# Padding of the per-expert token lists moved from data-dependent tail stores to one broadcast store per batch

A Trainium2 kernel in raw Bass, reviewed for correctness before it was run.

## The reference

~~~python
import numpy as np
import jax
import jax.numpy as jnp
def _softmax(x, axis=-1):
    return jax.nn.softmax(x, axis=axis)
def _gelu(x):
    return jax.nn.gelu(x, approximate=True)
def _silu(x):
    return jax.nn.silu(x)
def _sigmoid(x):
    return jax.nn.sigmoid(x)
def _layernorm(x, axis=-1, eps=1e-05):
    m = jnp.mean(x, axis=axis, keepdims=True)
    v = jnp.var(x, axis=axis, keepdims=True)
    return (x - m) / jnp.sqrt(v + eps)
def _scatter_add(tgt, idx, src, axis=0):
    return tgt.at[idx].add(src)
def _segment_sum(src, seg, n):
    return jax.ops.segment_sum(src, seg, n)
kernel_name = 'mk_flamingo_gated_d1_seqx_r4_055dad'
def setup_inputs(seed: int=0):
    np.random.seed(seed)
    _w = jnp.asarray
    def _rec_inputs():
        import jax
        import jax.numpy as jnp
        _rk = jax.random.key(seed)
        x = -0.0002928 + 1 * jax.random.normal(jax.random.fold_in(_rk, 1), (8, 512, 256), jnp.float32)
        _lenS = 512 - jax.random.randint(jax.random.fold_in(_rk, 7), (8,), 0, max(1, 512 // 4) + 1, jnp.int32)
        _lenS2 = 1024 - jax.random.randint(jax.random.fold_in(_rk, 8), (8,), 0, max(1, 1024 // 4) + 1, jnp.int32)
        _ctx_1024P = jax.random.normal(jax.random.fold_in(_rk, 11), (8, 16, 256), jnp.float32)
        _ctx_1024c = jax.random.dirichlet(jax.random.fold_in(_rk, 511), 0.3 * jnp.ones((16,), jnp.float32), (8, 1024))
        _ctx_1024t = jnp.einsum('bsk,bkd->bsd', _ctx_1024c, _ctx_1024P)
        _ctx_1024t = _ctx_1024t * jax.lax.rsqrt(jnp.mean(jnp.square(_ctx_1024t)) + 1e-12) * 0.953939
        ctx_1024 = -1.52775e-05 + 0.999936 * (_ctx_1024t + 0.3 * jax.random.normal(jax.random.fold_in(_rk, 611), (8, 1024, 256), jnp.float32))
        _g = jax.random.normal(jax.random.fold_in(_rk, 9001), (2, 1), jnp.float32)
        _g = jnp.sign(_g) * jnp.maximum(jnp.abs(_g), 1.0) + (_g == 0) * 1.0
        g_xattn = _g[0]
        g_ffn = _g[1]
        return (x, ctx_1024, g_xattn, g_ffn)
    x, ctx_1024, g_xattn, g_ffn = _rec_inputs()
    def _L0_xattn_setup():
        import jax, jax.numpy as jnp
        import numpy as np
        DIM = 256
        NUM_HEADS = 8
        HEAD_DIM = 64
        INNER = NUM_HEADS * HEAD_DIM
        key = jax.random.key(seed)
        ks = jax.random.split(key, 7)
        B, N, M = (8, 128, 1024)
        x = jax.random.normal(ks[0], (B, N, DIM), dtype=jnp.float32)
        context = jax.random.normal(ks[1], (B, M, DIM), dtype=jnp.float32)
        s_in = 1.0 / np.sqrt(DIM)
        s_inner = 1.0 / np.sqrt(INNER)
        Wq = jax.random.normal(ks[2], (DIM, INNER), dtype=jnp.float32) * s_in
        Wk = jax.random.normal(ks[3], (DIM, INNER), dtype=jnp.float32) * s_in
        Wv = jax.random.normal(ks[4], (DIM, INNER), dtype=jnp.float32) * s_in
        Wo = jax.random.normal(ks[5], (INNER, DIM), dtype=jnp.float32) * s_inner
        bo = jax.random.normal(ks[6], (DIM,), dtype=jnp.float32) * 0.01
        return {'x': x, 'context': context, 'Wq': Wq, 'Wk': Wk, 'Wv': Wv, 'Wo': Wo, 'bo': bo}
    _L0_xattn_all = _L0_xattn_setup()
    _L0_xattn_in = {k: v for k, v in _L0_xattn_all.items() if k in ('Wq', 'Wk', 'Wv', 'Wo', 'bo')}
    del _L0_xattn_all
    def _L0_ffn_setup():
        import jax, jax.numpy as jnp
        import numpy as np
        import math
        DMODEL = 256
        DFF = 1024
        NUM_EXPERTS = 8
        TOPK = 2
        CAP_FACTOR = 1.25
        EPS = 1.1920929e-07
        def _trunc_normal(key, shape, fan_in, scale=1.0):
            std = scale * (1.0 / fan_in) ** 0.5
            return jax.random.truncated_normal(key, -2.0, 2.0, shape, jnp.float32) * std
        key = jax.random.key(seed)
        ks = jax.random.split(key, 5)
        return {'x': jax.random.normal(ks[0], (2, 512, DMODEL), jnp.float32), 'router_weight': _trunc_normal(ks[1], (NUM_EXPERTS, DMODEL), DMODEL), 'ff_pre_act_weight': _trunc_normal(ks[2], (NUM_EXPERTS, DFF, DMODEL), DMODEL), 'gate_weight': _trunc_normal(ks[3], (NUM_EXPERTS, DFF, DMODEL), DMODEL), 'ff_post_act_weight': _trunc_normal(ks[4], (NUM_EXPERTS, DMODEL, DFF), DFF)}
    _L0_ffn_all = _L0_ffn_setup()
    _L0_ffn_in = {k: v for k, v in _L0_ffn_all.items() if k in ('router_weight', 'ff_pre_act_weight', 'gate_weight', 'ff_post_act_weight')}
    del _L0_ffn_all
    return {'x': x, 'ctx_1024': ctx_1024, 'g_xattn': g_xattn, 'g_ffn': g_ffn, 'L0_xattn_Wq': _L0_xattn_in['Wq'], 'L0_xattn_Wk': _L0_xattn_in['Wk'], 'L0_xattn_Wv': _L0_xattn_in['Wv'], 'L0_xattn_Wo': _L0_xattn_in['Wo'], 'L0_xattn_bo': _L0_xattn_in['bo'], 'L0_ffn_router_weight': _L0_ffn_in['router_weight'], 'L0_ffn_ff_pre_act_weight': _L0_ffn_in['ff_pre_act_weight'], 'L0_ffn_gate_weight': _L0_ffn_in['gate_weight'], 'L0_ffn_ff_post_act_weight': _L0_ffn_in['ff_post_act_weight']}
def reference(x, ctx_1024, g_xattn, g_ffn, L0_xattn_Wq, L0_xattn_Wk, L0_xattn_Wv, L0_xattn_Wo, L0_xattn_bo, L0_ffn_router_weight, L0_ffn_ff_pre_act_weight, L0_ffn_gate_weight, L0_ffn_ff_post_act_weight):
    import jax
    import jax.numpy as jnp
    def _L0_xattn_ref(x, context, Wq, Wk, Wv, Wo, bo):
        import jax, jax.numpy as jnp
        import numpy as np
        DIM = 256
        NUM_HEADS = 8
        HEAD_DIM = 64
        INNER = NUM_HEADS * HEAD_DIM
        B, N, _ = x.shape
        M = context.shape[1]
        scale = HEAD_DIM ** (-0.5)
        q = (x @ Wq).reshape(B, N, NUM_HEADS, HEAD_DIM).transpose(0, 2, 1, 3)
        k = (context @ Wk).reshape(B, M, NUM_HEADS, HEAD_DIM).transpose(0, 2, 1, 3)
        v = (context @ Wv).reshape(B, M, NUM_HEADS, HEAD_DIM).transpose(0, 2, 1, 3)
        attn = jax.nn.softmax(jnp.einsum('bhnd,bhmd->bhnm', q, k) * scale, axis=-1)
        out = jnp.einsum('bhnm,bhmd->bhnd', attn, v)
        out = out.transpose(0, 2, 1, 3).reshape(B, N, INNER)
        return out @ Wo + bo
    def _L0_ffn_ref(x, router_weight, ff_pre_act_weight, gate_weight, ff_post_act_weight):
        import jax, jax.numpy as jnp
        import numpy as np
        import math
        DMODEL = 256
        DFF = 1024
        NUM_EXPERTS = 8
        TOPK = 2
        CAP_FACTOR = 1.25
        EPS = 1.1920929e-07
        def _trunc_normal(key, shape, fan_in, scale=1.0):
            std = scale * (1.0 / fan_in) ** 0.5
            return jax.random.truncated_normal(key, -2.0, 2.0, shape, jnp.float32) * std
        orig_shape = x.shape
        h = x.reshape(-1, DMODEL)
        T = h.shape[0]
        logits = jnp.einsum('th,eh->te', h, router_weight)
        probs = jax.nn.softmax(logits.astype(jnp.float32), axis=-1)
        topk_probs, selected = jax.lax.top_k(probs, TOPK)
        topk_probs = topk_probs / jnp.maximum(topk_probs.sum(-1, keepdims=True), EPS)
        flat_tokens = jnp.repeat(jnp.arange(T), TOPK)
        flat_experts = selected.reshape(-1)
        flat_weights = topk_probs.reshape(-1)
        A = T * TOPK
        capacity = max(1, math.ceil(CAP_FACTOR * A / NUM_EXPERTS))
        weight_order = jnp.argsort(-flat_weights, stable=True)
        grouped_order = jnp.argsort(flat_experts[weight_order], stable=True)
        sort_order = weight_order[grouped_order]
        se = flat_experts[sort_order]
        st = flat_tokens[sort_order]
        sw = flat_weights[sort_order]
        counts = jnp.bincount(se, length=NUM_EXPERTS)
        offsets = jnp.cumsum(counts) - counts
        slot = jnp.arange(A) - offsets[se]
        keep = slot < capacity
        sw = jnp.where(keep, sw, 0.0)
        token_wsum = jnp.zeros(T, jnp.float32).at[st].add(sw)
        kept_w = sw / jnp.maximum(token_wsum[st], EPS)
        FC = NUM_EXPERTS * capacity
        dispatch = jnp.where(keep, se * capacity + slot, FC)
        expert_inputs = jnp.zeros((FC + 1, DMODEL), x.dtype).at[dispatch].set(h[st])
        expert_inputs = expert_inputs[:FC].reshape(NUM_EXPERTS, capacity, DMODEL)
        pre = jnp.einsum('ech,edh->ecd', expert_inputs, ff_pre_act_weight)
        gate = jnp.einsum('ech,edh->ecd', expert_inputs, gate_weight)
        expert_out = jnp.einsum('ecd,ehd->ech', pre * jax.nn.silu(gate), ff_post_act_weight)
        eo_flat = jnp.concatenate([expert_out.reshape(FC, DMODEL), jnp.zeros((1, DMODEL), x.dtype)], axis=0)
        updates = eo_flat[dispatch] * kept_w.astype(x.dtype)[:, None]
        out = jnp.zeros((T, DMODEL), x.dtype).at[st].add(updates)
        return out.reshape(orig_shape)
    x = x + jnp.tanh(g_xattn[0]) * _L0_xattn_ref(_layernorm(x, axis=-1), ctx_1024, L0_xattn_Wq, L0_xattn_Wk, L0_xattn_Wv, L0_xattn_Wo, L0_xattn_bo)
    x = x + jnp.tanh(g_ffn[0]) * _L0_ffn_ref(_layernorm(x, axis=-1), L0_ffn_router_weight, L0_ffn_ff_pre_act_weight, L0_ffn_gate_weight, L0_ffn_ff_post_act_weight)
    return x
_drawn_inputs = setup_inputs
def setup_inputs(seed=0):
    import zlib
    import numpy as np
    out = dict(_drawn_inputs(seed))
    spreads = {}
    factors = {'L0_xattn_bo': 3.243}
    for name, (base, spread) in spreads.items():
        noise = np.random.default_rng([zlib.crc32(name.encode()), seed]).standard_normal(out[name].shape)
        drawn = base * np.exp(spread * noise) if base else spread * noise
        out[name] = jnp.asarray(drawn.astype(out[name].dtype))
    for name, factor in factors.items():
        out[name] = (out[name] * factor).astype(out[name].dtype)
    return out
~~~

## The kernel before

This version passed the check below.

Parts that the change does not touch are left out, as marked.

~~~python
from contextlib import ExitStack
import concourse.bass as bass
from concourse import mybir
from concourse.bass import ds
F32 = mybir.dt.float32
F32R = mybir.dt.float32r
BF16 = mybir.dt.bfloat16
I32 = mybir.dt.int32
U32 = mybir.dt.uint32
ALU = mybir.AluOpType
ACT = mybir.ActivationFunctionType
AX = mybir.AxisListType
P = 128
B, N, D = 8, 512, 256
M = 1024
H, DH = 8, 64
INNER = H * DH
T = B * N
KC = D // P
QT = N // P
KT = M // P
UNITS = H * QT
PAIRS = H // 2
SCALE = DH ** -0.5
LN_EPS = 1e-5
E = 8
GROUPS = P // E
GT = T // GROUPS
FF = 1024
FC = FF // P
EPS = 1.1920929e-07
CAPACITY = (T * 2 * 5 + 4 * E - 1) // (4 * E)
WEIGHT_BITS = 30
CHUNK = 256
ST = CHUNK // P
LEAST_CHUNKS = 3
MOST_CHUNKS = 2 * T // CHUNK + LEAST_CHUNKS * E
PAD = LEAST_CHUNKS * CHUNK
PIECE = 512
PIECES = 3 * KC * FF // PIECE
PER_WEIGHT = PIECES // 3
BEHIND = 3
ROWS = T + PAD
RW = D + 4
JOBS = {
# ... lines 46 to 70 left out
LN_STEPS = 6
GATE_STEPS = 27
RANK_STEPS = 5
CONSTS = 16
NEXT_FROM = 22
SLOT_OF = {job: u for u, jobs in JOBS.items() for job in jobs}
END_STEPS = 29
# ... lines 78 to 109 left out
RING = Body(1, True, True, True, 0, None).end
START = Body(-1, False, False, True, RING, None)
FIRST = Body(0, False, True, True, START.end - RING, START)
MIDDLE = Body(1, True, True, True, FIRST.end - RING, None)
MIDDLE.before = MIDDLE
LAST = Body(B - 1, True, True, False, MIDDLE.end - RING, MIDDLE)
END = Body(B, True, False, False, LAST.end - RING, LAST)
assert RING % 2 == 0 and MIDDLE.end - RING == FIRST.end - RING
def at(b, per_batch, n):
    return b * per_batch + n
def until(eng, sem, value):
    if not isinstance(value, int) or value > 0:
        eng.wait_ge(sem, value)
def build(nc, x, ctx_t, g_attn, g_ffn, wq, wk, wv, wo, bo, rw_t, w1_t, wg_t, w2_t, out):
    lists = nc.dram_tensor("lists", (E * ROWS, RW), F32, kind="Internal").ap()
    weights_of = nc.dram_tensor("weights_of", (E * ROWS, 1), F32, kind="Internal").ap()
    with ExitStack() as ctx:
        def sem(name):
            return ctx.enter_context(nc.semaphore(name))
        def tile(where, name, shape, dt=F32):
            return where.enter_context(nc.sbuf_tensor(name, shape, dt))
        ident = tile(ctx, "ident", [P, P])
        tanh_g = tile(ctx, "tanh_g", [P, 2])
        assigned = tile(ctx, "assigned", [P, E, T // P])
        list_end = tile(ctx, "list_end", [P, E])
        expert_row = tile(ctx, "expert_row", [P, E])
        same_expert = tile(ctx, "same_expert", [P, P])
        before_it = tile(ctx, "before_it", [P, P])
# ... lines 138 to 156 left out
        x_sum = tile(attn, "x_sum", [P, QT, D])
        rows = tile(attn, "rows", [P, QT, RW])
        bias_o = tile(attn, "bias_o", [P, D])
        rw = tile(attn, "rw", [P, KC, E])
# ... lines 161 to 188 left out
        attn.close()
        moe = ExitStack()
        w_raw = [tile(moe, f"{n}_raw", [P, KC * FF]) for n in ("w1", "wg", "w2")]
        w_parts = [[[tile(moe, f"{n}_{part}{i}", [P, KC * FF], F32R) for n in ("w1", "wg", "w2")]
                    for part in "hl"] for i in range(2)]
        w_h, w_l = [parts[0] for parts in w_parts], [parts[1] for parts in w_parts]
        e_rows = tile(moe, "e_rows", [P, ST, RW])
        et_h = tile(moe, "et_h", [P, KC, CHUNK], F32R)
        et_l = tile(moe, "et_l", [P, KC, CHUNK], F32R)
        silu = tile(moe, "silu", [P, CHUNK])
        act_f = tile(moe, "act_f", [P, 2, CHUNK])
        act_h = tile(moe, "act_h", [P, FC, CHUNK], F32R)
        act_l = tile(moe, "act_l", [P, FC, CHUNK], F32R)
        y = tile(moe, "y", [P, ST, D])
        pad_rows = tile(moe, "pad_rows", [P, ST, RW])
        zeros = tile(moe, "zeros", [P, PAD // P, D])
        y_weight = tile(moe, "y_weight", [P, ST])
        next_token = tile(moe, "next_token", [P, ST])
        y_token = tile(moe, "y_token", [P, ST], U32)
        y_at = tile(moe, "y_at", [P, ST], U32)
        e_base = tile(moe, "e_base", [P, 1])
        by_expert = tile(moe, "by_expert", [P, GT])
        work = tile(moe, "work", [P, 5, GT])
        threshold = tile(moe, "threshold", [P, 1], I32)
        candidate = tile(moe, "candidate", [P, 1], I32)
        raised = tile(moe, "raised", [P, 1], I32)
        bit = tile(moe, "bit", [P, 1], I32)
        bit_f = tile(moe, "bit_f", [P, 1])
        counts = tile(moe, "counts", [P, 4])
        table_f = tile(moe, "table_f", [P, 3, E])
        table = tile(moe, "table", [P, 4, E], I32)
        moe.close()
        banks = ExitStack()
        scores = banks.enter_context(nc.psum_tensor("scores", [P, 2, M], F32))
        turned = banks.enter_context(nc.psum_tensor("turned", [P, KT, P], F32))
        ring = banks.enter_context(nc.psum_tensor("ring", [P, 2, 512], F32))
        banks.close()
        banks = ExitStack()
        ffn1 = banks.enter_context(nc.psum_tensor("ffn1", [P, 4, 2, CHUNK], F32))
        e_turned = banks.enter_context(nc.psum_tensor("e_turned", [P, KC, CHUNK], F32))
        ffn2 = banks.enter_context(nc.psum_tensor("ffn2", [P, ST, 512], F32))
        misc = banks.enter_context(nc.psum_tensor("misc", [P, 512], F32))
# ... lines 231 to 270 left out
        gathered = sem("gathered")
        search_seq = sem("search_seq")
        search_bits = sem("search_bits")
        counted = sem("counted")
        summed = sem("summed")
        masked = sem("masked")
        ranked = sem("ranked")
        kept = sem("kept")
        wsum_done = sem("wsum_done")
        table_done = sem("table_done")
        fw_done = sem("fw_done")
        fw_stored = sem("fw_stored")
        pads_ready = sem("pads_ready")
        pads_stored = sem("pads_stored")
        first_pads = sem("first_pads")
        w_loaded = [sem(f"w_loaded{i}") for i in range(3)]
        w_first_hi = sem("w_first_hi")
        w_hi = sem("w_hi")
        w_split = sem("w_split")
        rows_loaded = sem("rows_loaded")
        e_turned_done = sem("e_turned_done")
        et_hi = sem("et_hi")
        et_lo = sem("et_lo")
        ffn1_done = sem("ffn1_done")
        silu_done = sem("silu_done")
        act_done = sem("act_done")
# ... lines 297 to 305 left out
        added = sem("added")
        def alone(eng):
            eng.sem_inc(waited, 1)
        def wait_filled(eng, body, c):
            eng.wait_ge(filled, at(body.b, RING, c + 1))
        def wait_drained(eng, body, c):
            until(eng, drained[c % 2], at(body.b, RING // 2, c // 2 + 1))
        def wait_all_drained(eng, body, places):
            for bank in range(2):
                of_bank = [c for c in places if c % 2 == bank]
                if of_bank:
                    wait_drained(eng, body, max(of_bank))
        def batches(eng, run):
            run(START)
            run(FIRST)
            for b in range(1, B - 1):
                run(MIDDLE.of(b))
            run(LAST)
            run(END)
        def wait_hi(eng, kind, b, n):
            eng.wait_ge(hi_done[kind], at(b, hi_events[kind], n + 1))
        def of_batch(body, job, u):
            kind, i, j = job
            b = body.b
            if kind == "o":
                return (b - 1 if u < 5 else b), i
            if u >= NEXT_FROM:
                b = b + 1
            return b, {"q": i, "k": 2 * i + j, "v": 4 * i + j, "x": i}[kind]
        def load_w(eng, i, e):
            w = (w1_t, wg_t, w2_t)[i]
            k = w.shape[0] // E
            eng.dma_start(w_raw[i][:, :].rearrange("p (c n) -> p c n", c=k // P),
                          w[ds(e * k, k), :].rearrange("(c p) n -> p c n", p=P))\
                .then_inc(w_loaded[i], 16)
        def pad_lists(eng, half):
            eng.wait_ge(table_done, 1)
            with eng.Fori(half * E // 2, (half + 1) * E // 2) as e:
                n = eng.value_load(table[0:1, 2, ds(e, 1)], min_val=0, max_val=T)
                row = eng.snap(n + e * ROWS)
                eng.dma_start(lists[ds(row, CHUNK), :].rearrange("(q p) c -> p q c", p=P),
                              pad_rows[:, :, :]).then_inc(pads_stored, 16)
        block = ctx.enter_context(nc.Block())
        @block.sync
        def _(sp):
            def load_x(b, dst, s):
                sp.dma_start(dst[:, :, :], x[ds(b * N, N), :].rearrange("(q p) d -> p q d", p=P))\
                    .then_inc(s, 16)
            def load_ctx(b, half):
                src = ctx_t[ds(b * D, D), half * (M // 2):(half + 1) * (M // 2)]
                sp.dma_start(ctx_raw[:, :, :], src.rearrange("(c p) m -> p c m", p=P))\
                    .then_inc(ctx_loaded, 16)
            def store_sum(b):
                sp.dma_start(out[ds(b * N, N), :].rearrange("(q p) d -> p q d", p=P), x_sum[:, :, :])\
                    .then_inc(sum_stored, 16)
            def start():
                load_x(0, x_in, x_loaded)
                load_ctx(0, 0)
                for i, (w, dst) in enumerate(((wq, probs[:, 0, :]), (wk, probs[:, 1, :]),
                                              (wv, x_sum[:, :, :].rearrange("p q d -> p (q d)")))):
                    sp.dma_start(dst.rearrange("p (c n) -> p c n", c=KC),
                                 w.rearrange("(c p) n -> p c n", p=P)).then_inc(raw_loaded[i], 16)
                sp.dma_start(tanh_g[:, 0:1], g_attn.partition_broadcast(P)).then_inc(small_loaded, 16)
                sp.dma_start(tanh_g[:, 1:2], g_ffn.partition_broadcast(P)).then_inc(small_loaded, 16)
                sp.dma_start(bias_o[:, :], bo.partition_broadcast(P)).then_inc(small_loaded, 16)
                sp.dma_start(rw[:, :, :], rw_t.rearrange("(c p) e -> p c e", p=P))\
                    .then_inc(small_loaded, 16)
                sp.wait_ge(ctx_split, 1)
                load_ctx(0, 1)
                sp.wait_ge(consts, CONSTS)
                for e in range(E):
                    sp.dma_start(lists[e * ROWS + CHUNK:e * ROWS + PAD, :]
                                 .rearrange("(q p) c -> p q c", p=P), rows[:, 0:(LEAST_CHUNKS - 1) * ST, :])\
                        .then_inc(first_pads, 16)
            def load_wo():
                for half in range(2):
                    sp.wait_ge(weights_split, 3 + half)
                    for copy_ in range(2):
                        sp.dma_start(x_sum[copy_ * DH:(copy_ + 1) * DH, :, :],
                                     wo[half * (INNER // 2):(half + 1) * (INNER // 2), :]
                                     .rearrange("(h p) d -> p h d", p=DH))\
                            .then_inc(raw_loaded[3 + half], 16)
                sp.wait_ge(weights_split, 5)
            def run(body):
                b = body.b
                if body is START:
                    start()
                    return
                if body.nxt:
                    wait_filled(sp, body, body.place(("v", 0, 0)))
                    alone(sp)
                    load_x(b + 1, x_in, x_loaded)
                if body.prev:
                    wait_drained(sp, body, body.where[("w", 1, 3)])
                    alone(sp)
                    store_sum(b - 1)
                if body.prev:
                    sp.wait_ge(sum_stored, at(b, 16, 0))
                    alone(sp)
                    sp.wait_ge(normed[1], at(b, QT, 0))
                    alone(sp)
                else:
                    load_wo()
                if body.own:
                    load_x(b, x_sum, sum_loaded)
                if body.nxt:
                    sp.wait_ge(ctx_split, at(b, 2, 2))
                    alone(sp)
                    if body.prev:
                        wait_filled(sp, body, body.where[("l", 0, 0)])
                        alone(sp)
                    load_ctx(b + 1, 0)
                    sp.wait_ge(ctx_split, at(b, 2, 3))
                    alone(sp)
                    load_ctx(b + 1, 1)
                elif body.own:
                    wait_filled(sp, body, max(body.where[job] for job in
                                              (("q", 3, 0), ("k", 3, 1), ("v", 1, 3))))
                    alone(sp)
                    for i in range(3):
                        load_w(sp, i, 0)
            batches(sp, run)
            sp.wait_ge(pads_ready, 3)
            sp.wait_ge(w_split, PIECES)
            for i in range(3):
                load_w(sp, i, 1)
            pad_lists(sp, 0)
            sp.wait_ge(pads_stored, 16 * E)
            def load_rows(row):
                sp.dma_start(e_rows[:, :, :],
                             lists[ds(row, CHUNK), :].rearrange("(q p) c -> p q c", p=P))\
                    .then_inc(rows_loaded, 16)
            sp.wait_ge(listed, 16 * 2 * QT * B)
            def expert(e, reload):
                chunks = sp.value_load(table[0:1, 0, ds(e, 1)], min_val=LEAST_CHUNKS, max_val=T // CHUNK)
                before = sp.value_load(table[0:1, 1, ds(e, 1)], min_val=0, max_val=MOST_CHUNKS)
                with sp.Fori(0, chunks) as j:
                    free = sp.snap(before + j + 1)
                    row = sp.snap(e * ROWS + j * CHUNK)
                    sp.wait_ge(e_turned_done, free)
                    sp.wait_ge(token_seen, free)
                    alone(sp)
                    load_rows(row)
                if reload:
                    for i in range(3):
                        sp.wait_ge(w_split, at(e, PIECES, PIECES + PER_WEIGHT * (i + 1)))
                        alone(sp)
                        load_w(sp, i, e + 2)
            with sp.Fori(0, E - 2) as e:
                expert(e, True)
            with sp.Fori(E - 2, E) as e:
                expert(e, False)
            total = sp.value_load(table[0:1, 3, 0:1], min_val=LEAST_CHUNKS, max_val=MOST_CHUNKS)
            free = sp.snap(total + 1)
            all_added = sp.snap(total * (16 * ST) + 16 * ST)
            sp.wait_ge(e_turned_done, free)
            sp.wait_ge(token_seen, free)
            alone(sp)
            load_rows(0)
            sp.wait_ge(rows_loaded, 16)
            sp.wait_ge(added, all_added)
            alone(sp)
        @block.gpsimd
        def _(pool):
# ... lines 470 to 480 left out
            const(nc.gpsimd.iota(token[:, :], [[P, QT]], base=0, channel_multiplier=1,
                                 allow_small_or_imprecise_dtypes=True))
            const(nc.gpsimd.iota(expert_row[:, :], [[ROWS, E]], base=0, channel_multiplier=0,
                                 allow_small_or_imprecise_dtypes=True))
            const(nc.gpsimd.iota(list_end[:, :], [[ROWS, E]], base=0, channel_multiplier=0,
                                 allow_small_or_imprecise_dtypes=True))
            pool.wait_ge(consts, 7)
            const(nc.gpsimd.iota(rows[:, :, D:D + 1], [[P, QT], [0, 1]], base=T + CHUNK,
                                 channel_multiplier=1, allow_small_or_imprecise_dtypes=True))
            const(nc.gpsimd.affine_select(out=ident[:, :], in_=ident[:, :], compare_op=ALU.is_equal,
                                          fill=0.0, base=0, pattern=[[-1, P]], channel_multiplier=1))
            const(nc.gpsimd.affine_select(out=earlier[:, :], in_=earlier[:, :],
                                          compare_op=ALU.is_gt, fill=0.0, base=0, pattern=[[1, P]],
                                          channel_multiplier=-1))
            grid = same_expert[:, :].rearrange("p (e c) -> p e c", e=E)
            const(nc.gpsimd.affine_select(out=grid, in_=grid, compare_op=ALU.is_ge, fill=0.0, base=0,
                                          pattern=[[-GROUPS, E], [0, GROUPS]], channel_multiplier=1))
            pool.wait_ge(consts, 15)
            const(nc.gpsimd.affine_select(out=grid, in_=grid, compare_op=ALU.is_ge, fill=0.0,
                                          base=GROUPS - 1, pattern=[[GROUPS, E], [0, GROUPS]],
                                          channel_multiplier=-1))
            def more_consts():
                nc.gpsimd.affine_select(out=before_it[:, :], in_=same_expert[:, :],
                                        compare_op=ALU.is_gt, fill=0.0, base=0, pattern=[[1, P]],
                                        channel_multiplier=-1).then_inc(more_done, 1)
                group = same_group[:, :].rearrange("p (e c) -> p e c", e=E)
                for k in range(E):
                    pool.wait_ge(more_done, 1 + k)
                    nc.gpsimd.affine_select(out=group, in_=group, compare_op=ALU.not_equal, fill=1.0,
                                            base=-GROUPS * k, pattern=[[0, E], [-1, GROUPS]],
                                            channel_multiplier=1).then_inc(more_done, 1)
            def split_ctx(b, half):
                part = slice(half * (M // 2), (half + 1) * (M // 2))
                pool.wait_ge(ctx_loaded, at(b, 32, 16 * (half + 1)))
                alone(pool)
                nc.gpsimd.tensor_scalar(ctx_h[:, :, part], ctx_raw[:, :, :], 1.0, 1.0,
                                        ALU.mult, ALU.mult).then_inc(ctx_hi, 1)
                pool.wait_ge(ctx_hi, at(b, 2, half + 1))
                nc.gpsimd.tensor_tensor(ctx_l[:, :, part], ctx_raw[:, :, :],
                                        ctx_h[:, :, part].bitcast(F32), ALU.subtract)\
                    .then_inc(ctx_split, 1)
            def make_pads():
                nc.gpsimd.memset(zeros[:, :, :], 0.0).then_inc(pads_ready, 1)
                nc.gpsimd.memset(pad_rows[:, :, :], 0.0).then_inc(pads_ready, 1)
                pool.wait_ge(pads_ready, 2)
                nc.gpsimd.iota(pad_rows[:, :, D:D + 1], [[P, ST], [0, 1]], base=T,
                               channel_multiplier=1, allow_small_or_imprecise_dtypes=True)\
                    .then_inc(pads_ready, 1)
            def power(which, b):
                pool.wait_ge(var_done[which], at(b, 1, 1))
                nc.gpsimd.tensor_tensor(norm[:, which, 1, :], norm[:, which, 0, :], minus_half[:, :],
                                        ALU.pow).then_inc(pow_done[which], 1)
            def normalise(which, b, src, dst):
                pool.wait_ge(ln_ready[which], at(b, 1, 1))
                alone(pool)
                for q in range(QT):
                    nc.gpsimd.tensor_scalar(dst[:, q, 0:D], src[:, q, :],
                                            norm[:, which, 4, q:q + 1], norm[:, which, 5, q:q + 1],
                                            ALU.mult, ALU.add).then_inc(normed[which], 1)
            def scatter(b, i):
                q, k = i // 2, i % 2
                if i == 0:
                    pool.wait_ge(list_row_done, at(b, 1, 1))
                    alone(pool)
                nc.gpsimd.indirect_dma_start(
                    lists[:, :], bass.IndirectOffsetOnAxis(ap=list_row[:, k, q:q + 1], axis=0),
                    rows[:, q, :], None).then_inc(listed, 16)
            def run(body):
                b = body.b
                for u in range(len(body.steps)):
                    if u % 2 == 0 and (body.own if u > 0 else body.prev):
                        pool.wait_ge(rec_done, at(b, UNITS // 2, u // 2))
                        alone(pool)
                        for n in (u - 2, u - 1):
                            k = n % 4
                            nc.gpsimd.tensor_scalar(probs[:, k, :], probs[:, k, :],
                                                    row_rec[:, k:k + 1], 1.0,
                                                    ALU.mult, ALU.mult).then_inc(scaled, 1)
                    if body is FIRST and u == 3:
                        more_consts()
                    if body is END and u == 13:
                        make_pads()
                    if body.prev:
                        if u == 8:
                            power(1, b - 1)
                        if u == 11:
                            pool.wait_ge(first_pads, 16 * E)
                            normalise(1, b - 1, x_sum, rows)
                        if body.own and u in (29, 30):
                            for k in range(QT):
                                scatter(b - 1, QT * (u - 29) + k)
                        if u == UNITS - 1:
                            pool.wait_ge(listed, at(b - 1, 16 * 2 * QT, 16 * 2 * QT))
                            alone(pool)
                    if body.own and u == 14:
                        pool.wait_ge(sum_loaded, at(b, 16, 16))
                        pool.wait_ge(bias_done, 1)
                        nc.gpsimd.tensor_tensor(
                            x_sum[:, :, :], x_sum[:, :, :],
                            bias_o[:, :].unsqueeze(1).to_broadcast([P, QT, D]), ALU.add)\
                            .then_inc(biased, 1)
                    if body.nxt:
# ... lines 583 to 587 left out
                            if body.own:
                                wait_filled(pool, body, max(body.where[job] for job in
                                                            (("k", 3, 1), ("v", 1, 3))))
                            split_ctx(b + 1, 0)
                        if u == 24:
                            split_ctx(b + 1, 1)
                if body is END:
                    for i in range(2 * QT):
                        scatter(b - 1, i)
            batches(pool, run)
            pool.wait_ge(listed, 16 * 2 * QT * B)
            pool.wait_ge(sum_stored, 16 * B)
            pool.wait_ge(pads_ready, 3)
            nc.gpsimd.dma_start(out[T:ROWS, :].rearrange("(q p) d -> p q d", p=P), zeros[:, :, :])\
                .then_inc(added, 16)
            nc.gpsimd.dma_start(weights_of.rearrange("(e t) o -> e (t o)", e=E)[:, T:ROWS],
                                zeros[0:E, 0:PAD // D, :].rearrange("p q d -> p (q d)"))\
                .then_inc(added, 16)
            pool.wait_ge(added, 16 * ST)
            pool.wait_ge(fw_stored, 16 * E)
            pool.wait_ge(pads_stored, 16 * E)
            def gather(g):
                pool.wait_ge(token_done, g + 1)
                alone(pool)
                for st in range(ST):
                    nc.gpsimd.indirect_dma_start(
                        y_weight[:, st:st + 1], None, weights_of[:, :],
                        bass.IndirectOffsetOnAxis(ap=y_at[:, st:st + 1], axis=0))\
                        .then_inc(weight_here, 16)
            def scatter_add(g):
                pool.wait_ge(added, g * (16 * ST) + 16 * ST)
                for st in range(ST):
                    pool.wait_ge(y_done[st], g + 2)
                    alone(pool)
                    nc.gpsimd.indirect_dma_start(
                        out[:, :], bass.IndirectOffsetOnAxis(ap=y_token[:, st:st + 1], axis=0),
                        y[:, st, :], None, compute_op=ALU.add).then_inc(added, 16)
            pool.wait_ge(table_done, 1)
            with pool.Fori(0, E) as e:
                chunks = pool.value_load(table[0:1, 0, ds(e, 1)], min_val=LEAST_CHUNKS,
                                         max_val=T // CHUNK)
                before = pool.value_load(table[0:1, 1, ds(e, 1)], min_val=0,
                                         max_val=MOST_CHUNKS)
                with pool.Fori(0, chunks) as j:
                    g = pool.snap(before + j)
                    gather(g)
                    scatter_add(g)
# ... lines 635 to 640 left out
        def _(pe):
# ... lines 642 to 779 left out
            pe.wait_ge(more_done, E + 1)
            pe.wait_ge(table_done, 1)
            turns = pe.value_load(table[0:1, 3, 1:2], min_val=1, max_val=WEIGHT_BITS)
            with pe.Fori(0, turns) as i:
                pe.wait_ge(counted, i + 1)
                nc.tensor.matmul(misc[:, 0:1], same_expert[:, :], counts[:, 0:1],
                                 start=True, stop=True).then_inc(summed, 1)
            pe.wait_ge(masked, 1)
            nc.tensor.matmul(misc[:, 0:1], same_expert[:, :], counts[:, 1:2], start=True, stop=True)
# ... lines 789 to 791 left out
            nc.tensor.matmul(misc[:, GT:2 * GT], same_group[:, :], work[:, 3, :],
                             start=True, stop=True).then_inc(wsum_done, 1)
            def turn_rows(loaded):
                pe.wait_ge(rows_loaded, loaded)
# ... lines 796 to 844 left out
        def _(act):
# ... lines 846 to 888 left out
            def run(body):
                b = body.b
                for u in range(len(body.steps)):
# ... lines 892 to 903 left out
                    if body.prev and u == 21:
                        wait_drained(act, body, body.where[("l", 0, 0)])
                        nc.scalar.activation(gate[:, 1, :, :], gate[:, 0, :, :], ACT.Exp)\
                            .then_inc(gate_exp, 1)
                    if body is END and u == 8:
                        wait_filled(act, body, body.where[("w", 1, 3)])
                        for i in range(3):
                            act.wait_ge(w_loaded[i], 16)
                            hi(w_h[0][i][:, :], w_raw[i][:, :]).then_inc(w_first_hi, 1)
                    if body is START and u in (19, 23):
                        flat = x_sum[:, :, :].rearrange("p q d -> p (q d)")
                        parts = (wq_h, probs[:, 0, :]), (wk_h, probs[:, 1, :]), (wv_h, flat)
                        for i in ((0,) if u == 19 else (1, 2)):
                            dst, raw = parts[i]
                            split_raw(i, raw, dst[:, :, :].rearrange("p c n -> p (c n)"), 1)
                    if body is FIRST and u in (5, 9):
                        half = (u - 5) // 4
                        part = slice(half * 4, half * 4 + 4)
                        act.wait_ge(raw_loaded[3 + half], 16 * 2)
                        hi(wo_x[DH:P, part, :], x_sum[DH:P, :, :])
                        hi(wo_h[:, part, :], x_sum[:, :, :]).then_inc(raw_hi, 1)
            act.wait_ge(small_loaded, 64)
            nc.scalar.activation(tanh_g[:, :], tanh_g[:, :], ACT.Tanh).then_inc(tanh_done, 1)
            batches(act, run)
            act.wait_ge(pads_ready, 3)
            pad_lists(act, 1)
            act.wait_ge(fw_done, 1)
            for e in range(E):
                act.dma_start(weights_of[e * ROWS:e * ROWS + T, :]
                              .rearrange("(c k) o -> c (k o)", k=GT),
                              by_expert[e * GROUPS:(e + 1) * GROUPS, :]).then_inc(fw_stored, 16)
            def finish(n):
                act.wait_ge(weight_here, n * (16 * ST))
                act.wait_ge(ffn2_done, n * ST)
                act.wait_ge(added, n * (16 * ST))
                nc.scalar.activation(y[:, 0, :], ffn2[:, 0, 0:D], ACT.Copy,
                                     scale=y_weight[:, 0:1]).then_inc(y_done[0], 1)
            def high_piece(e, parity, p):
                i, cols = p // PER_WEIGHT, slice(p % PER_WEIGHT * PIECE, (p % PER_WEIGHT + 1) * PIECE)
                if p % PER_WEIGHT == 0:
                    act.wait_ge(w_loaded[i], at(e, 16, 32))
                    alone(act)
                hi(w_h[1 - parity][i][:, cols], w_raw[i][:, cols]).then_inc(w_hi, 1)
            def chunk(g, follows, e=None, parity=None, pieces=()):
# ... lines 948 to 961 left out
            hi(et_h[:, :, :], e_turned[:, :, :]).then_inc(et_hi, 1)
            act.wait_ge(table_done, 1)
            def expert(e, parity, first, second):
                chunks = act.value_load(table[0:1, 0, ds(e, 1)], min_val=LEAST_CHUNKS,
                                        max_val=T // CHUNK)
                before = act.value_load(table[0:1, 1, ds(e, 1)], min_val=0, max_val=MOST_CHUNKS)
                chunk(act.snap(before + 0), False, e, parity, first)
                chunk(act.snap(before + 1), True, e, parity, second)
                with act.Fori(2, chunks) as j:
                    chunk(act.snap(before + j), True)
# ... lines 972 to 979 left out
        def _(v):
# ... lines 981 to 1089 left out
            def place_rows(body, c):
# ... lines 1091 to 1095 left out
                nc.vector.tensor_tensor(gate[:, 7, :, :],
                                        bank[:, 0:QT * E].rearrange("p (q e) -> p q e", e=E),
                                        list_end[:, :].unsqueeze(1).to_broadcast([P, QT, E]),
                                        ALU.add).then_inc(rank_seq, 1)
                nc.vector.tensor_copy(rows[:, :, D], token[:, :]).then_inc(rank_seq, 1)
                after(2)
                nc.vector.tensor_tensor(list_end[:, :], list_end[:, :],
# ... lines 1103 to 1161 left out
            def highest(b, n):
                k = n % 4
                v.wait_ge(scores_done, at(b, UNITS, n + 1))
                nc.vector.tensor_reduce(
                    neg_max[:, k:k + 1], scores[:, n % 2, :].rearrange("p (a c) -> p a c", a=2),
                    AX.XY, ALU.max, negate=True).then_inc(neg_done, 1)
            def low_turned(b, n, j):
                keys, toks = slice(4 * j, 4 * j + 4), slice((n // 2 % 2) * P, (n // 2 % 2 + 1) * P)
# ... lines 1170 to 1270 left out
            nc.vector.tensor_tensor(table[:, 1, :], table_f[:, 1, :], table_f[:, 0, :], ALU.subtract)
            nc.vector.tensor_copy(table[:, 3, 0:1], table_f[:, 1, E - 1:E]).then_inc(table_done, 1)
            own(nc.vector.memset(threshold[:, :], 0))
            own(nc.vector.memset(bit_f[:, :], float(1 << (WEIGHT_BITS - 1))))
# ... lines 1275 to 1278 left out
            v.wait_ge(search_seq, 13)
            v.wait_ge(table_done, 1)
            turns = v.value_load(table[0:1, 3, 1:2], min_val=1, max_val=WEIGHT_BITS)
            with v.Fori(0, turns) as i:
# ... lines 1283 to 1331 left out
            def finish(n):
                v.wait_ge(weight_here, n * (16 * ST))
                v.wait_ge(ffn2_done, n * ST + 1)
                v.wait_ge(added, n * (16 * ST))
                nc.vector.tensor_scalar(y[:, 1, :], ffn2[:, 1, 0:D], y_weight[:, 1:2], None,
                                        ALU.mult).then_inc(y_done[1], 1)
# ... lines 1338 to 1349 left out
            def chunk(g, follows, e=None, parity=None, pieces=()):
                for c in range(FC):
# ... lines 1352 to 1362 left out
                    if c == 4:
                        v.wait_ge(added, g * (16 * ST) + 16 * ST)
                        v.wait_ge(token_seen, g + 2)
                        nc.vector.tensor_copy(y_token[:, :], next_token[:, :]).then_inc(token_copied, 1)
# ... lines 1367 to 1373 left out
            low_rows(1)
            v.wait_ge(table_done, 1)
            def expert(e, parity, first, second):
                chunks = v.value_load(table[0:1, 0, ds(e, 1)], min_val=LEAST_CHUNKS,
# ... lines 1378 to 1393 left out
def kernel(x, ctx_1024, g_xattn, g_ffn, L0_xattn_Wq, L0_xattn_Wk, L0_xattn_Wv, L0_xattn_Wo,
# ... lines 1395 to 1398 left out
    from concourse.bass_utils import run_bass_kernel_spmd
    def flat(a, rows):
        return np.ascontiguousarray(np.asarray(a)).reshape(rows, -1)
    def turned(a):
# ... lines 1403 to 1415 left out
    args = {name: nc.dram_tensor(name, a.shape, mybir.dt.from_np(a.dtype), kind="ExternalInput").ap()
            for name, a in arrays.items()}
    out = nc.dram_tensor("out", (ROWS, D), F32, kind="ExternalOutput").ap()
# ... lines 1419 to 1422 left out
~~~

## The change

The change pads every expert's list ahead of time, so that no store depends on the final counts. One block of N padding rows is written to a DRAM tensor `pads`. During each batch, sync broadcasts it into the next N rows of all eight lists, and the scatter of that batch waits on `lists_padded`. The loops that stored padding after the routing table was ready, their SBUF tile and their semaphores are removed, which shortens the path from the last batch to the expert phase.

~~~diff
--- before.py
+++ after.py
@@ -121,8 +121,9 @@
     if not isinstance(value, int) or value > 0:
         eng.wait_ge(sem, value)
 def build(nc, x, ctx_t, g_attn, g_ffn, wq, wk, wv, wo, bo, rw_t, w1_t, wg_t, w2_t, out):
     lists = nc.dram_tensor("lists", (E * ROWS, RW), F32, kind="Internal").ap()
+    pads = nc.dram_tensor("pads", (N, RW), F32, kind="Internal").ap()
     weights_of = nc.dram_tensor("weights_of", (E * ROWS, 1), F32, kind="Internal").ap()
     with ExitStack() as ctx:
         def sem(name):
             return ctx.enter_context(nc.semaphore(name))
@@ -199,9 +200,8 @@
         act_f = tile(moe, "act_f", [P, 2, CHUNK])
         act_h = tile(moe, "act_h", [P, FC, CHUNK], F32R)
         act_l = tile(moe, "act_l", [P, FC, CHUNK], F32R)
         y = tile(moe, "y", [P, ST, D])
-        pad_rows = tile(moe, "pad_rows", [P, ST, RW])
         zeros = tile(moe, "zeros", [P, PAD // P, D])
         y_weight = tile(moe, "y_weight", [P, ST])
         next_token = tile(moe, "next_token", [P, ST])
         y_token = tile(moe, "y_token", [P, ST], U32)
@@ -279,10 +279,10 @@
         wsum_done = sem("wsum_done")
         table_done = sem("table_done")
         fw_done = sem("fw_done")
         fw_stored = sem("fw_stored")
-        pads_ready = sem("pads_ready")
-        pads_stored = sem("pads_stored")
+        zeros_ready = sem("zeros_ready")
+        lists_padded = sem("lists_padded")
         first_pads = sem("first_pads")
         w_loaded = [sem(f"w_loaded{i}") for i in range(3)]
         w_first_hi = sem("w_first_hi")
         w_hi = sem("w_hi")
@@ -337,15 +337,8 @@
             k = w.shape[0] // E
             eng.dma_start(w_raw[i][:, :].rearrange("p (c n) -> p c n", c=k // P),
                           w[ds(e * k, k), :].rearrange("(c p) n -> p c n", p=P))\
                 .then_inc(w_loaded[i], 16)
-        def pad_lists(eng, half):
-            eng.wait_ge(table_done, 1)
-            with eng.Fori(half * E // 2, (half + 1) * E // 2) as e:
-                n = eng.value_load(table[0:1, 2, ds(e, 1)], min_val=0, max_val=T)
-                row = eng.snap(n + e * ROWS)
-                eng.dma_start(lists[ds(row, CHUNK), :].rearrange("(q p) c -> p q c", p=P),
-                              pad_rows[:, :, :]).then_inc(pads_stored, 16)
         block = ctx.enter_context(nc.Block())
         @block.sync
         def _(sp):
             def load_x(b, dst, s):
@@ -372,12 +365,14 @@
                     .then_inc(small_loaded, 16)
                 sp.wait_ge(ctx_split, 1)
                 load_ctx(0, 1)
                 sp.wait_ge(consts, CONSTS)
-                for e in range(E):
-                    sp.dma_start(lists[e * ROWS + CHUNK:e * ROWS + PAD, :]
-                                 .rearrange("(q p) c -> p q c", p=P), rows[:, 0:(LEAST_CHUNKS - 1) * ST, :])\
-                        .then_inc(first_pads, 16)
+                sp.dma_start(pads.rearrange("(q p) c -> p q c", p=P), rows[:, :, :])\
+                    .then_inc(first_pads, 16)
+            def pad_lists(b):
+                part = lists.rearrange("(e r) c -> e r c", e=E)[:, b * N:(b + 1) * N, :]
+                sp.dma_start(part, pads.unsqueeze(0).to_broadcast([E, N, RW]))\
+                    .then_inc(lists_padded, 16)
             def load_wo():
                 for half in range(2):
                     sp.wait_ge(weights_split, 3 + half)
                     for copy_ in range(2):
@@ -407,8 +402,11 @@
                 else:
                     load_wo()
                 if body.own:
                     load_x(b, x_sum, sum_loaded)
+                    if body is FIRST:
+                        sp.wait_ge(first_pads, 16)
+                    pad_lists(b)
                 if body.nxt:
                     sp.wait_ge(ctx_split, at(b, 2, 2))
                     alone(sp)
                     if body.prev:
@@ -424,14 +422,11 @@
                     alone(sp)
                     for i in range(3):
                         load_w(sp, i, 0)
             batches(sp, run)
-            sp.wait_ge(pads_ready, 3)
             sp.wait_ge(w_split, PIECES)
             for i in range(3):
                 load_w(sp, i, 1)
-            pad_lists(sp, 0)
-            sp.wait_ge(pads_stored, 16 * E)
             def load_rows(row):
                 sp.dma_start(e_rows[:, :, :],
                              lists[ds(row, CHUNK), :].rearrange("(q p) c -> p q c", p=P))\
                     .then_inc(rows_loaded, 16)
@@ -518,15 +513,8 @@
                 pool.wait_ge(ctx_hi, at(b, 2, half + 1))
                 nc.gpsimd.tensor_tensor(ctx_l[:, :, part], ctx_raw[:, :, :],
                                         ctx_h[:, :, part].bitcast(F32), ALU.subtract)\
                     .then_inc(ctx_split, 1)
-            def make_pads():
-                nc.gpsimd.memset(zeros[:, :, :], 0.0).then_inc(pads_ready, 1)
-                nc.gpsimd.memset(pad_rows[:, :, :], 0.0).then_inc(pads_ready, 1)
-                pool.wait_ge(pads_ready, 2)
-                nc.gpsimd.iota(pad_rows[:, :, D:D + 1], [[P, ST], [0, 1]], base=T,
-                               channel_multiplier=1, allow_small_or_imprecise_dtypes=True)\
-                    .then_inc(pads_ready, 1)
             def power(which, b):
                 pool.wait_ge(var_done[which], at(b, 1, 1))
                 nc.gpsimd.tensor_tensor(norm[:, which, 1, :], norm[:, which, 0, :], minus_half[:, :],
                                         ALU.pow).then_inc(pow_done[which], 1)
@@ -540,8 +528,10 @@
             def scatter(b, i):
                 q, k = i // 2, i % 2
                 if i == 0:
                     pool.wait_ge(list_row_done, at(b, 1, 1))
+                    alone(pool)
+                    pool.wait_ge(lists_padded, at(b, 16, 16))
                     alone(pool)
                 nc.gpsimd.indirect_dma_start(
                     lists[:, :], bass.IndirectOffsetOnAxis(ap=list_row[:, k, q:q + 1], axis=0),
                     rows[:, q, :], None).then_inc(listed, 16)
@@ -558,14 +548,14 @@
                                                     ALU.mult, ALU.mult).then_inc(scaled, 1)
                     if body is FIRST and u == 3:
                         more_consts()
                     if body is END and u == 13:
-                        make_pads()
+                        nc.gpsimd.memset(zeros[:, :, :], 0.0).then_inc(zeros_ready, 1)
                     if body.prev:
                         if u == 8:
                             power(1, b - 1)
                         if u == 11:
-                            pool.wait_ge(first_pads, 16 * E)
+                            pool.wait_ge(first_pads, 16)
                             normalise(1, b - 1, x_sum, rows)
                         if body.own and u in (29, 30):
                             for k in range(QT):
                                 scatter(b - 1, QT * (u - 29) + k)
@@ -596,17 +586,16 @@
                         scatter(b - 1, i)
             batches(pool, run)
             pool.wait_ge(listed, 16 * 2 * QT * B)
             pool.wait_ge(sum_stored, 16 * B)
-            pool.wait_ge(pads_ready, 3)
+            pool.wait_ge(zeros_ready, 1)
             nc.gpsimd.dma_start(out[T:ROWS, :].rearrange("(q p) d -> p q d", p=P), zeros[:, :, :])\
                 .then_inc(added, 16)
             nc.gpsimd.dma_start(weights_of.rearrange("(e t) o -> e (t o)", e=E)[:, T:ROWS],
                                 zeros[0:E, 0:PAD // D, :].rearrange("p q d -> p (q d)"))\
                 .then_inc(added, 16)
             pool.wait_ge(added, 16 * ST)
             pool.wait_ge(fw_stored, 16 * E)
-            pool.wait_ge(pads_stored, 16 * E)
             def gather(g):
                 pool.wait_ge(token_done, g + 1)
                 alone(pool)
                 for st in range(ST):
@@ -924,10 +913,8 @@
                         hi(wo_h[:, part, :], x_sum[:, :, :]).then_inc(raw_hi, 1)
             act.wait_ge(small_loaded, 64)
             nc.scalar.activation(tanh_g[:, :], tanh_g[:, :], ACT.Tanh).then_inc(tanh_done, 1)
             batches(act, run)
-            act.wait_ge(pads_ready, 3)
-            pad_lists(act, 1)
             act.wait_ge(fw_done, 1)
             for e in range(E):
                 act.dma_start(weights_of[e * ROWS:e * ROWS + T, :]
                               .rearrange("(c k) o -> c (k o)", k=GT),
~~~

## The check

The check is the build for the chip, then a run in the instruction-level simulator with its race detector on. The run must end, and the outputs must be finite and agree with the reference within bounds. The ways it can end:

A. it passes
B. a data race: two accesses to the same memory (SBUF, PSUM or DRAM) that nothing orders, a PSUM bank conflict among them
C. a semaphore race: a wait that different increments can meet, or an increment or clear that is not ordered with a wait and can change what the wait sees
D. deadlock or hang: instructions wait on each other for ever, whether the build finds the cycle, the simulator stops, or the run times out
E. NaN or inf turns up in an output or on the way
F. wrong values: finite, but they differ from the reference by more than the check allows
G. a read of memory that was never written or still holds another tile's data, or an access out of bounds
H. the build refuses the kernel: no space, an operand or instruction that the hardware rules do not allow, or a check of the builder such as low-precision accumulation
I. the chip stops the program with an error

## The review, before the run

**Coverage and contents: safe.** `pad_lists(b)` writes rows 512b to 512b+511 of each list, so eight calls cover rows 0 to 4095. A list is read up to 16 chunks of 256, which is 4096 rows. Padding tokens come from `base=T + CHUNK` and run from 4352 to 4863, below ROWS = 4864. A 256-row chunk takes 256 different values of r mod 512, so no index repeats within a scatter-add. Weights and `out` are zeroed on rows T to ROWS.

**`pads`.** It is written once from `rows`, and `sp.wait_ge(first_pads, 16)` precedes the first broadcast. The pool waits for the same 16 before `normalise` overwrites `rows`. Both counts match the single DMA.

**Rows of `lists`.** After batch b a list holds at most 512(b+1) rows. Scatter b therefore needs pads 0 to b, and `at(b, 16, 16)` is 16(b+1). Pad b+1 touches only later rows. The last scatter waits for 128, which needs all eight stores. `listed` then carries that order to the sync loads, so dropping `pads_stored` is harmless there.

**`lists_padded`, the intermediate counts.** Scatter b-1 runs in body b at `u in (29, 30)` and waits for 16b. Sync issues pad b earlier in body b, right after `load_x(b, x_sum, sum_loaded)`. Nothing on sync waits for pad b-1 before that.
- Its waits in between are on `ctx_split`, `filled`, `drained`, `sum_stored` and `normed`.
- The `normed` wait reaches back through the pool only to scatter b-2, which waited for 16(b-1), that is, pads 0 to b-2.

So pad b can be issued without any wait on `lists_padded` for pad b-1. With b = 1, the wait for 16 can be met by pad 0 or by pad 1, and only pad 0 covers the rows scatter 0 writes. The Trainium skill, "DMA: Bandwidth & Descriptors", says that completion is not FIFO per issuing engine and asks for one semaphore per in-flight slot. In time pad 0 should finish long before step 29, so values would probably be right. The old code avoided this pattern: `first_pads` and `pads_stored` were waited for in full.

**`table` on sync.** The removed helper held sync's only `eng.wait_ge(table_done, 1)`. Act, pool, PE and vector keep their own. Sync now reads `table[0:1, 0, ds(e, 1)]` after waiting only for `w_split` and `listed`. `listed` follows `list_row_done`, which vector signals during the batches, while the table is written afterwards. Unless the first 12 `w_split` increments come after the table in vector's order, the table read races with its write. The lines that would settle this are not shown. This would surface much later than the batch-1 wait.

**SBUF layout.** Removing `pad_rows` moves `zeros` and later tiles down by 2080 bytes. `zeros` stays inside the range that was cleared at the same step. The small tiles that follow, from `y_weight` to `table`, now overlie other attention bytes. That is a small risk of a new overlap with something still read.

**Deadlock.** Pads are issued for b = 0 to 7 and no wait asks for more than 128. `zeros_ready` gets one increment and one wait for 1. No cycle is visible.

**Build.** The broadcast source is a stride-0 leading dimension of 8 on a DRAM pattern; sync may issue a plain DRAM-to-DRAM copy. With rows kept at 1040 bytes there are 4096 runs, 512 per engine if eight engines are used, far below the 65,535 limit.

**Numerics.** Padding rows still meet zero weights, and real rows are unchanged.

The place that deserves the least trust is the scatter's intermediate wait on `lists_padded`; the missing `table_done` wait on sync comes second.

A 0.13, B 0.22, C 0.57, D 0.01, E 0.01, F 0.02, G 0.02, H 0.02, I 0.00

Forecast: C

## The result

The version failed with a semaphore race.

~~~text
SemaphoreRace: Pool (I-650) waits for semaphore $165 lists_padded >= 16, which can be met by SP (I-77) (incremented it to 16) and also by SP (I-95) (incremented it to 32): on hardware the wait may pass after either.
~~~

## The repair

A later version passed the same check. Against the failing version:

~~~diff
--- before.py
+++ after.py
@@ -364,18 +364,20 @@
                 sp.dma_start(rw[:, :, :], rw_t.rearrange("(c p) e -> p c e", p=P))\
                     .then_inc(small_loaded, 16)
                 sp.wait_ge(ctx_split, 1)
                 load_ctx(0, 1)
                 sp.wait_ge(consts, CONSTS)
                 sp.dma_start(pads.rearrange("(q p) c -> p q c", p=P), rows[:, :, :])\
                     .then_inc(first_pads, 16)
             def pad_lists(b):
                 part = lists.rearrange("(e r) c -> e r c", e=E)[:, b * N:(b + 1) * N, :]
+                until(sp, lists_padded, at(b, 16, 0))
+                alone(sp)
                 sp.dma_start(part, pads.unsqueeze(0).to_broadcast([E, N, RW]))\
                     .then_inc(lists_padded, 16)
             def load_wo():
                 for half in range(2):
                     sp.wait_ge(weights_split, 3 + half)
                     for copy_ in range(2):
                         sp.dma_start(x_sum[copy_ * DH:(copy_ + 1) * DH, :, :],
                                      wo[half * (INNER // 2):(half + 1) * (INNER // 2), :]
                                      .rearrange("(h p) d -> p h d", p=DH))\
@@ -420,18 +422,19 @@
                     wait_filled(sp, body, max(body.where[job] for job in
                                               (("q", 3, 0), ("k", 3, 1), ("v", 1, 3))))
                     alone(sp)
                     for i in range(3):
                         load_w(sp, i, 0)
             batches(sp, run)
             sp.wait_ge(w_split, PIECES)
             for i in range(3):
                 load_w(sp, i, 1)
+            sp.wait_ge(table_done, 1)
             def load_rows(row):
                 sp.dma_start(e_rows[:, :, :],
                              lists[ds(row, CHUNK), :].rearrange("(q p) c -> p q c", p=P))\
                     .then_inc(rows_loaded, 16)
             sp.wait_ge(listed, 16 * 2 * QT * B)
             def expert(e, reload):
                 chunks = sp.value_load(table[0:1, 0, ds(e, 1)], min_val=LEAST_CHUNKS, max_val=T // CHUNK)
                 before = sp.value_load(table[0:1, 1, ds(e, 1)], min_val=0, max_val=MOST_CHUNKS)
                 with sp.Fori(0, chunks) as j:
~~~

## Which parts matter

Each of these was run through the same check:

- only the part of the repair at lines 373 to 373 (from `sp.dma_start(part, pads.unsqueeze(0).to_broadcast([E, N, RW]))\`) of the failing version: failed with a data race ("RaceCondition: Single-core race (core 0) / READ(table) without proper synchronization with prior op WRITE(table) which is DVE instruction #1785, but this READ is only synchronized with DVE instructions through #1778. / Prior Instruction I-18816 : DVE TensorScalarPtr wait:S[search_seq]>=6 out=[dt.int32@table_set:[[32, 128], [1, 8]]] in=[dt.int32@table_set+24:[[32, 128], [1, 8]], 3] op0=AluOpType.max reverse0=False op1=AluOpType.bypass reverse1=False apply_transpose=False is_tensor_scalar_addr=False is_scalar_tensor_tensor=False is_tensor_tensor_scan=False")
- only the part of the repair at lines 429 to 429 (from `def load_rows(row):`) of the failing version: failed with a semaphore race, as before

## Why

The fault is that all eight list-padding stores share one semaphore, and a later store is issued without a wait for the earlier one's increment. Sync issues each store with

`sp.dma_start(part, pads.unsqueeze(0).to_broadcast([E, N, RW]))\`

followed by `.then_inc(lists_padded, 16)`. The pool waits in `scatter` with

`pool.wait_ge(lists_padded, at(b, 16, 16))`.

`at` is `b * per_batch + n`, so scatter 0 waits for 16. It is issued by the pool in body 1, at `u in (29, 30)`. By then sync may have issued pad 0 in FIRST and pad 1 in body 1. Before pad 1 sync waits on `ctx_split`, `filled`, `drained`, `sum_stored` and `normed[1]`, and none of these is a wait on `lists_padded` for pad 0's increment. The `normed[1]` wait in body 1 answers to the pool's step 11, which comes before its step 29. Pad 1 is therefore not held behind the pool's wait either.

The counter can stand at 16 or at 32 when the wait passes. That is the tool's message: the wait for `lists_padded >= 16` can be met by SP (I-77), to 16, and by SP (I-95), to 32. By the counts these are pads 0 and 1. The same reading applies to scatters 1 to 6, which wait for 32 up to 112. The wait for 128 needs all eight stores.

The first part of the repair removes this. Before each store it adds

`until(sp, lists_padded, at(b, 16, 0))`

For b = 0 the value is 0 and `until` emits nothing. For b = 1 sync waits for 16, so pad 1 starts only after pad 0 has fully landed, and so on by batch. At most one store is then in flight on the semaphore, and 16(b+1) can first be reached only by pad b. This is a cure: it puts the missing order between the increments of the stores. The `alone(sp)` line beside it was not run separately.

The second part, `sp.wait_ge(table_done, 1)`, has nothing to do with the reported message. The version with only that line failed with the semaphore race as before. It repairs a second fault of the same change. The removed `pad_lists(eng, half)` began with `eng.wait_ge(table_done, 1)`, and sync's call to it held sync's only wait on `table_done`.

With only the first part, the check went on to a data race. A READ(table) was ordered with vector instructions through #1778, while the write is #1785. That write is a max with 3, `LEAST_CHUNKS`, into the first eight columns of `table`, the row that `expert` reads with `table[0:1, 0, ds(e, 1)]`. The message does not name the reading engine. The other engines keep their own `table_done` waits, and the repair that adds the sync wait passes, so the reader is on sync.

So both parts are needed, each for its own fault. The evidence does not settle which of sync's remaining waits reached #1778. It also does not settle whether the semaphore race alone would have changed any value in the simulator. One semaphore per store in flight would be another repair of the first fault, not run.

## On a chip

The reported fault likely does no harm here: before pad b sync waits on `sum_stored` for a store issued after pad b-1 on the same queue. The Trainium skill, "DMA: Bandwidth & Descriptors", says that a wait can pass on a later DMA's increments while an earlier one on the same semaphore is still landing, but also that a DMA's increment on an engine lands only after every earlier write from that engine. A late pad 0 would overwrite scattered token rows, but the `sum_stored` wait comes before pad 1, so this looks unlikely; no chip run is shown.

## The review in hindsight

The review was right in letter and cause. The deciding step was to list sync's waits between pad b-1 and pad b and find that "Nothing on sync waits for pad b-1 before that", then to trace `normed` back only to scatter b-2. The example with b = 1, "the wait for 16 can be met by pad 0 or by pad 1", is the tool's message.

It also raised the second fault, left open because the lines that would settle it are not shown: "The removed helper held sync's only `eng.wait_ge(table_done, 1)`", and placed it after the first. The run with only the first repair part confirmed both.

One small gap: the build paragraph allows for eight engines, but that number was not carried into the semaphore count.

## What to carry to other kernels

When several DMAs share one semaphore and a reader waits for an intermediate count, check that the DMAs beyond that count are issued only after a wait for it, or give each one in flight its own semaphore. When a helper is deleted, list the waits it contained and look for later reads on that engine that relied on them. After the first reported fault is repaired, run the check again: here a data race lay behind the semaphore race.
